# A change to a kernel

A Trainium2 kernel in raw Bass. Each change is traced through the code before it is run; then its result is given, and at the end why.

## The inputs

The reference program's inputs, by name, type and shape:

~~~text
x: float32 [1, 128, 256]
ctx_1024: float32 [1, 12544, 256]
mask_BxSxS2_bf0: bool [1, 128, 12544]
L0_xattn_Wq: float32 [256, 256]
L0_xattn_bq: float32 [256]
L0_xattn_Wk: float32 [256, 256]
L0_xattn_bk: float32 [256]
L0_xattn_Wv: float32 [256, 256]
L0_xattn_bv: float32 [256]
L0_attn_Wqvk: float32 [256, 768]
L0_attn_Wo: float32 [256, 256]
L0_ffn_w_gate: float32 [768, 256]
L0_ffn_w_up: float32 [768, 256]
L0_ffn_w_down: float32 [256, 768]
~~~

## The kernel

This version passes the check below. Parts that the changes do not touch are left out, as marked.

~~~python
import concourse.bass as bass
from concourse import mybir
from contextlib import ExitStack
H = 16
HD = 16
D = H * HD
Q = 128
SK = 12544
F = 768
P = 128
DC = D // P
KT = SK // P
T = 7
NB = KT // T
BK = T * P
HK = BK // 2
HT = H // DC
PR = H // 2
SLOTS = 3
STRIDE = SLOTS + 1
SR = 96
VW = HD + 1
TILE_ROWS = P // 4
PAIR_ROWS = P // 2
MAX_ROWS = (32, 96)
NG = H // 2
PIECES = 4
UP = (6, 8)
# ... lines 29 to 34 stand in the diff
               ("k", 1, 0), None, ("v", 2), None, ("k", 1, 1), None, ("v", 3), None)
ROOT_GUESS = 1597463007.0
LEAST = -3.0e38
# ... lines 38 to 44 left out
LAG = NG // 2
# ... lines 46 to 51 left out
WARM = (14, 10, 7, 8, 9, 13, 6, 2)
def perceiver_layer(nc: bass.Bass, x_d, ctx_d, maskn_d, maskt_d, wqn_d, wqr_d, bqn_d, bqr_d, wk_d, bk_d, wv_d, bv_d,
                    wqvk_d, wo_d, wgate_d, wup_d, wdown_d, eye_d, headmask_d, pairmask_d, causal_d, out_d):
# ... lines 55 to 62 stand in the diff
        def sb(name, shape, dt=f32):
            return enter(nc.sbuf_tensor(name, shape, dt))
        def sem(name):
            return enter(nc.semaphore(name))
        early = sb("early", [P, 2 * DC * BK + 3 * BK + 2 * T * H * VW])
        ctx_t = early[:, 0:DC * BK]
        staged = early[:, DC * BK:DC * BK + BK].bitcast(bf16).rearrange("p (b h k) -> p b h k", b=2, h=2)
        running_at, o2 = DC * BK + BK, DC * BK + BK + H * HK // 2
        running = early[:, running_at:o2].bitcast(bf16).rearrange("p (h k) -> p h k", h=H)
        v_new = early[:, o2:o2 + 2 * T * H * VW].rearrange("p (b t h w) -> p b t h w", b=2, t=T, h=H)
# ... lines 73 to 83 stand in the diff
        probs = [area[:, n * UP[0] * 2 * Q:(UP[0] + n * UP[1]) * 2 * Q] for area in (middle, late) for n in range(2)]
# ... lines 85 to 91 stand in the diff
        w_hi = sb("w_hi", [P, 2, DC, D], f32r)
        w_lo = sb("w_lo", [P, 2, DC, D], f32r)
        wqvk = sb("wqvk", [P, DC, 3 * D])
# ... lines 95 to 97 left out
        bk = sb("bk", [P, DC])
        bv = sb("bv", [P, D])
        eye = sb("eye", [P, P])
# ... lines 101 to 109 left out
        mask_b = sb("mask_b", [P, 2, BK], bf16)
# ... lines 111 to 115 left out
        xt = sb("xt", [P, DC, Q])
        block_max = sb("block_max", [P, H, 4])
        row_max, run_max = block_max[:, :, 2], block_max[:, :, 3]
        peak = sb("peak", [P, 2])
        stats = sb("stats", [P, 24])
# ... lines 121 to 126 stand in the diff
        w_scale = sb("w_scale", [P, WN // BLOCK])
        w_rec = sb("w_rec", [P, WN // BLOCK])
        ps_a = enter(nc.psum_tensor("ps_a", [P, 7, 512], f32))
        ps_k = enter(nc.psum_tensor("ps_k", [P, 512], f32))
        ps_v = ps_a[:, 6, :]
        UNIT_BANK = (0, UP[0] // 2)
        attended = ps_k[:, :]
        ps_x = ps_a[:, 4, :]
        flipped_banks = (ps_a[:, 4, :], ps_a[:, 5, :], ps_v, ps_k[:, :])
# ... lines 136 to 138 left out
        bk_in, bv_in, causal_in, attn_w_in, ffn_w_in = (
            sem(n) for n in ("bk_in", "bv_in", "causal_in", "attn_w_in", "ffn_w_in"))
        mask_all_in = [sem(f"mask_all_in{i}") for i in range(2)]
        first_in = [sem(f"first_in{i}") for i in range(2)]
        ctx_in = [sem(f"ctx_in{i}") for i in range(2)]
        mask_in = [sem(f"mask_in{i}") for i in range(2)]
        mask_t_in = [sem(f"mask_t_in{i}") for i in range(2)]
# ... lines 146 to 152 stand in the diff
            sem(n) for n in ("consts_set", "row_mask_clear", "rows_ready", "x3_ready", "bias_ready", "eye_spread"))
        ctx_hi_ready, ctx_split, w_split = sem("ctx_hi_ready"), sem("ctx_split"), sem("w_split")
        shared_scored = sem("shared_scored")
# ... lines 156 to 161 stand in the diff
        scored, exp_done, prob_slots_free = (sem(n) for n in ("scored", "exp_done", "prob_slots_free"))
        q_ready, q_projected, q_copied, q_spread = sem("q_ready"), sem("q_projected"), sem("q_copied"), sem("q_spread")
        normed, transposed, transposed_copied = sem("normed"), sem("transposed"), sem("transposed_copied")
# ... lines 165 to 178 left out
        rows_rounded, gate_scale_ready, gate_shifted = sem("rows_rounded"), sem("gate_scale_ready"), sem("gate_shifted")
        last_scale_ready, part_shifted, part_ready, down_done, result_ready = (
            sem(n) for n in ("last_scale_ready", "part_shifted", "part_ready", "down_done", "result_ready"))
# ... lines 182 to 187 stand in the diff
        down_wt = down_w[:, :].rearrange("p (t o) -> p t o", t=FT)
        q2_split = late[:, 0:2 * D].rearrange("p (e m q) -> p e m q", e=2, m=DC)
        k2_t = late[:, H * Q:H * Q + DC * Q].rearrange("p (m k) -> p m k", m=DC)
        v2_sb = late[:, 2304:2304 + H * VW].rearrange("p (h w) -> p h w", h=H)
# ... lines 192 to 194 left out
        qr = v_in[:, 0:PR * Q].rearrange("p (a q) -> p a q", a=PR)
        qh = v_in[:, PR * Q:2 * PR * Q].rearrange("p (a q) -> p a q", a=PR)
# ... lines 197 to 199 left out
        def first_piece(tile, n):
            c, half = n % 2, slice(n // 2 * HK, (n // 2 + 1) * HK)
            return tile[:, c, half]
        def group_heads(u):
            m, e, n = u // 4, u // 2 % 2, u % 2
            rows = ((2, 3), (0, 1)) if n == 0 else ((0, 1), (2, 3))
# ... lines 206 to 217 left out
        def max_rows(ab, part):
            row, a = MAX_ROWS[ab], part * PR // 2
# ... lines 220 to 226 left out
        def _(sp):
            sp.dma_start(x0[:], x_d).then_inc(x_in, 16)
            sp.dma_start(eye[:], eye_d).then_inc(eye_in, 16)
            sp.dma_start(w_kv[:, 0:DC * D], wk_d.rearrange("p c n -> p (c n)")).then_inc(wk_in, 16)
            for n in range(2):
                half = slice(n * HK, (n + 1) * HK)
                sp.dma_start(ctx_t.rearrange("p (c k) -> p c k", c=DC)[:, :, half], ctx_d[0][:, :, half]).then_inc(first_in[n], 16)
            sp.dma_start(w_kv[:, DC * D:], wv_d.rearrange("p c n -> p (c n)")).then_inc(wv_in, 16)
            sp.dma_start(wqn[:], wqn_d).then_inc(wqn_in, 16)
            sp.dma_start(bk[:], bk_d).then_inc(bk_in, 16)
            sp.dma_start(bqn[:], bqn_d).then_inc(bq_in, 16)
            sp.dma_start(head_mask[:], headmask_d).then_inc(masks_in, 16)
            for n in range(2):
                blocks = slice(n * NB // 2, (n + 1) * NB // 2)
                sp.dma_start(mask_all.rearrange("p (b k) -> p b k", b=NB)[:, blocks, :],
                             maskn_d[blocks].rearrange("b p k -> p b k")).then_inc(mask_all_in[n], 16)
            sp.dma_start(causal[:], causal_d).then_inc(causal_in, 16)
            sp.wait_ge(row_mask_clear, 1)
            for slot in range(1, STRIDE):
                sp.dma_start(row_mask[slot::STRIDE, 0:2], pairmask_d[0:2 * HD, :]).then_inc(rows_in, 16)
            sp.dma_start(row_mask[SLOTS::STRIDE, 2:4], pairmask_d[0:2 * HD, :]).then_inc(rows_in, 16)
            sp.dma_start(ctx_bufs[1], ctx_d[1]).then_inc(ctx_in[1], 16)
            sp.dma_start(bv[:], bv_d).then_inc(bv_in, 16)
            sp.dma_start(wqvk[:], wqvk_d).then_inc(attn_w_in, 16)
            sp.dma_start(wo[:], wo_d).then_inc(attn_w_in, 16)
            def load(s, par):
                sp.wait_ge(ctx_split, (s - 1) * PIECES)
# ... lines 254 to 286 stand in the diff
                store_values(NB - 2 + par, par)
# ... lines 288 to 325 stand in the diff
            def split_context(s, par, first):
                for n in range(PIECES):
                    pool.wait_ge(ctx_hi_ready, s * PIECES + n + 1)
                    if not first:
                        pool.wait_ge(run_taken, (s - 2) * NG + LAG + 2 * n)
                    c, half = n // 2, slice(n % 2 * HK, (n % 2 + 1) * HK)
                    nc.gpsimd.tensor_tensor(ctx_lo[:, par, c, half], ctx_bufs[par][:, c * BK:(c + 1) * BK][:, half],
                                            ctx_hi[:, par, c, half].bitcast(f32), ALU.subtract).then_inc(ctx_split, 1)
            def load_rows(s, par, first):
                if not first:
                    pool.wait_ge(mask_in[par], (s - par) * 8)
                    pool.wait_ge(max_scored, (s - 1) * NG)
                pool.dma_start(mask_b[:, par, :], maskn_d[s].bitcast(u8)).then_inc(mask_in[par], 16)
            def spread_queries(ab):
                nc.gpsimd.tensor_scalar(q_stack[:, :, ab, :], qr, row_mask[:, ab:ab + 1], 1.0, ALU.mult,
                                        ALU.mult).then_inc(q_spread, 1)
                nc.gpsimd.tensor_scalar(qh, qr, row_mask[:, 2 + ab:3 + ab], 1.0, ALU.mult, ALU.mult).then_inc(q_spread, 1)
                pool.wait_ge(q_spread, 4 * ab + 1)
                nc.gpsimd.tensor_scalar(q_stack[:, :, ab, :], q_stack[:, :, ab, :].bitcast(f32), row_mask[:, 4:5], 1.0,
                                        ALU.mult, ALU.mult).then_inc(q_spread, 1)
                pool.wait_ge(q_spread, 4 * ab + 3)
                nc.gpsimd.tensor_tensor(q_stack[:, :, ab, :], q_stack[:, :, ab, :].bitcast(f32), qh,
                                        ALU.add).then_inc(q_spread, 1)
                pool.wait_ge(q_spread, 4 * ab + 4)
# ... lines 350 to 352 left out
            pool.wait_ge(ctx_split, PIECES)
# ... lines 354 to 360 left out
            for n, (fill, value) in enumerate(fills[-2:]):
                nc.gpsimd.memset(fill, value).then_inc(consts_set, 1)
                pool.wait_ge(consts_set, len(fills) - 1 + n)
            split_context(3, 1, False)
            load_rows(3, 1, False)
            with pool.Fori(2, NB // 2) as i:
                split_context(i * 2, 0, False)
                load_rows(i * 2, 0, False)
                split_context(i * 2 + 1, 1, False)
# ... lines 370 to 376 stand in the diff
                pool.dma_start(mask_b[:, b, :], maskt_d[b].bitcast(u8)).then_inc(mask_t_in[b], 16)
            with pool.Fori(1, NB // 2) as i:
                for par in range(2):
                    b = i * 2 + par
                    pool.wait_ge(mask_t_in[par], i * 16)
                    pool.wait_ge(scored, (b - 1) * UNITS)
                    pool.dma_start(mask_b[:, par, :], maskt_d[b].bitcast(u8)).then_inc(mask_t_in[par], 16)
        @block.scalar
        def _(act):
            def high_piece(s, par, n):
                c, half = n // 2, slice(n % 2 * HK, (n % 2 + 1) * HK)
                act.wait_ge(ctx_in[par], s * 8 + par * 8)
                nc.scalar.copy(ctx_hi[:, par, c, half], ctx_bufs[par][:, c * BK:(c + 1) * BK][:, half]).then_inc(ctx_hi_ready, 1)
# ... lines 390 to 392 left out
            def high_weights(part, arrived):
                act.wait_ge(arrived, 16)
                nc.scalar.copy(w_hi[:, part].rearrange("p c n -> p (c n)"),
                               w_kv[:, part * DC * D:(part + 1) * DC * D]).then_inc(w_high, 1)
            act.wait_ge(consts_set, 6)
            nc.scalar.activation(stats[:, 20:21], magic[:, 0:1], ACT.Sqrt)
            act.wait_ge(eye_in, 16)
            nc.scalar.copy(eye_4.rearrange("p (n s) -> p n s", s=STRIDE),
                           eye[:, :].unsqueeze(2).to_broadcast([P, P, STRIDE])).then_inc(eye_spread, 1)
# ... lines 402 to 404 left out
            for n in range(PIECES):
                act.wait_ge(first_in[n // 2], 16)
                nc.scalar.copy(first_piece(ctx_hi[:, 0], n), first_piece(ctx_bufs[0].rearrange("p (c k) -> p c k", c=DC), n)
                               ).then_inc(ctx_hi_ready, 1)
            high_weights(1, wv_in)
            act.wait_ge(bk_in, 16)
            def evacuate_keys(s, par, m, n, first):
# ... lines 412 to 418 stand in the diff
                tiles = V_TILES[k]
                nc.scalar.copy(v_new[:, par, tiles[0]:tiles[-1] + 1, :, 0:HD],
                               ps_v[:, 0:len(tiles) * D].rearrange("p (t h d) -> p t h d", t=len(tiles), h=H)
                               ).then_inc(v_evacuated, 1)
            def copy_scores(s, u):
                act.wait_ge(max_scored, s * NG + u + 1)
                if isinstance(s, int) and s == 0:
                    nc.scalar.copy(copied_rows(u), pair_scores(u, 0)).then_inc(run_taken, 1)
                else:
                    act.wait_ge(run_taken, s * NG + u - 1)
                    nc.scalar.copy(staged[:, u % 2], pair_scores(u, 0)).then_inc(max_copied, 1)
            def evacuate(s, par, first=False, ahead=2):
                if not (isinstance(s, int) and s < 2):
                    act.wait_ge(max_scored, (s - 1) * NG)
                    act.wait_ge(v_stored[par], (s - par) * 8)
                for slot, work in enumerate(PROJECTIONS):
# ... lines 435 to 439 left out
                    if work[0] == "v":
                        evacuate_values(s, par, work[1])
                        if first and work[1] == 0:
                            nc.scalar.mul(big_eye[:], eye[:], BIG).then_inc(eyes_set, 1)
                            nc.scalar.copy(eye_b[:], eye[:]).then_inc(eyes_set, 1)
# ... lines 445 to 452 left out
                    else:
                        evacuate_keys(s, par, work[1], work[2], isinstance(s, int) and s < 2)
                        if first and slot == 0:
                            act.wait_ge(bq_in, 16)
                            nc.scalar.mul(bqs[:], bqn[:], HD ** -0.5).then_inc(bias_ready, 1)
                            act.wait_ge(bias_ready, 1)
                            act.wait_ge(q_projected, 1)
                            for m in range(DC):
                                nc.scalar.activation(x3[:, m * Q:(m + 1) * Q], ps_a[:, 1, m * Q:(m + 1) * Q], ACT.Identity,
                                                     bias=bqs[:, m:m + 1], scale=HD ** -0.5).then_inc(x3_ready, 1)
# ... lines 463 to 485 left out
            for par in range(2):
                act.wait_ge(v_stored[par], 16 * NB // 2)
            with act.Fori(0, NB // 2) as i:
                for u in range(2 * UNITS):
                    n = i * 2 * UNITS + u
                    act.wait_ge(scored, n + 1)
                    act.wait_ge(prob_slots_free, n + 1)
                    width = len(GROUPS[u % UNITS]) * 2 * Q
                    nc.scalar.activation(probs[u % SLOTS_P][:, 0:width],
                                         ps_a[:, UNIT_BANK[u % 2]:UNIT_BANK[u % 2] + UP[u % 2] // 2, :].rearrange("p a n -> p (a n)"),
                                         ACT.Exp).then_inc(exp_done, 1)
# ... lines 497 to 502 left out
            nc.scalar.copy(v2_sb[:, :, 0:HD], ps_a[:, 5, 0:D].rearrange("p (h d) -> p h d", h=H)).then_inc(v2_copied, 1)
# ... lines 504 to 511 left out
            nc.scalar.copy(xt[:, :, :].rearrange("p c q -> p (c q)"), ps_k[:, 0:D]).then_inc(transposed_copied, 1)
# ... lines 513 to 523 left out
            nc.scalar.activation(up_q, up_q, ACT.Identity, bias=magic[:, 1:2]).then_inc(up_unshifted, 1)
# ... lines 525 to 536 left out
        def _(dve):
            steps = [0]
            def link(instruction):
                steps[0] += 1
                instruction.then_inc(dve_steps, 1)
                dve.wait_ge(dve_steps, steps[0])
# ... lines 543 to 559 left out
            def low_piece(n):
                dve.wait_ge(ctx_hi_ready, n + 1)
                nc.vector.tensor_tensor(first_piece(ctx_lo[:, 0], n), first_piece(ctx_bufs[0].rearrange("p (c k) -> p c k", c=DC), n),
                                        first_piece(ctx_hi[:, 0], n).bitcast(f32), ALU.subtract).then_inc(ctx_split, 1)
            def low_weights(part):
                dve.wait_ge(w_high, part + 1)
                nc.vector.tensor_tensor(w_lo[:, part].rearrange("p c n -> p (c n)"), w_kv[:, part * DC * D:(part + 1) * DC * D],
                                        w_hi[:, part].rearrange("p c n -> p (c n)").bitcast(f32),
                                        ALU.subtract).then_inc(w_split, 1)
# ... lines 569 to 572 left out
            dve.wait_ge(bk_in, 16)
            def low_keys(s, par, m, n):
                half = slice(n * HK, (n + 1) * HK)
# ... lines 576 to 583 stand in the diff
            low_piece(3)
            dve.wait_ge(masks_in, 16)
            link(nc.vector.tensor_reduce(parity_mask[:], head_mask[:, :].rearrange("p (j e) -> p e j", e=2), AX.X, ALU.max))
            dve.wait_ge(x3_ready, DC)
            nc.vector.tensor_tensor(q_pair[:, :, :, :].rearrange("p e m q -> p e (m q)"),
                                    x3[:, :].unsqueeze(1).to_broadcast([P, 2, D]),
                                    parity_mask[:, :].unsqueeze(2).to_broadcast([P, 2, D]), ALU.mult).then_inc(q_ready, 1)
# ... lines 591 to 598 left out
            dve.wait_ge(rows_in, 16 * STRIDE)
            link(nc.vector.tensor_tensor(row_mask[:, 4:6], row_mask[:, 0:4:2], row_mask[:, 1:4:2], ALU.add))
            link(nc.vector.tensor_scalar(row_mask[:, 5:6], row_mask[:, 5:6], -2.0, None, ALU.mult))
            nc.vector.tensor_tensor(row_mask[:, 4:5], row_mask[:, 4:5], row_mask[:, 5:6], ALU.add).then_inc(rows_ready, 1)
            dve.wait_ge(flag_summed, 1)
            nc.vector.tensor_scalar(flag_i[0:1, 0:1], ps_a[0:1, 3, 0:1], 0.0, None, ALU.is_gt).then_inc(flag_ready, 1)
            def maximum(s, par, u):
                known = isinstance(s, int)
                dve.wait_ge(max_scored, s * NG + u + 1)
                nc.vector.tensor_reduce(block_max[:, 2 * u:2 * u + 2, par], pair_scores(u, 1), AX.X, ALU.max).then_inc(max_taken, 1)
                if not (known and s == 0):
                    if u % LAG == 0:
                        dve.wait_ge(run_taken, (s - 1) * NG + LAG + u)
                    dve.wait_ge(max_copied, (s - 1) * NG + u + 1)
                    nc.vector.tensor_tensor(copied_rows(u), copied_rows(u), staged[:, u % 2], ALU.max).then_inc(run_taken, 1)
            def fold_block_maxima(s, par):
                dve.wait_ge(max_taken, s * NG + NG)
                dve.wait_ge(row_max_ready, s + 1)
                nc.vector.tensor_tensor(row_max, row_max, block_max[:, :, par], ALU.max).then_inc(row_max_ready, 1)
# ... lines 618 to 624 stand in the diff
                    if u == NG - 1:
                        fold_block_maxima(s - 1, 1 - par)
            step(0, 0, range(H - 2 * LAG, H, 2))
            step(1, 1)
            with dve.Fori(1, NB // 2) as i:
                step(i * 2, 0)
                step(i * 2 + 1, 1)
            for u in range(LAG, NG):
                maximum(NB - 1, 1, u)
            dve.wait_ge(run_taken, NB * NG)
            dve.wait_ge(max_taken, NB * NG)
            dve.wait_ge(row_max_ready, NB)
            width = HK // 2
            while width >= HK // 16:
                link(nc.vector.tensor_tensor(running[:, :, 0:width], running[:, :, 0:width], running[:, :, width:2 * width],
                                             ALU.max))
                width //= 2
            link(nc.vector.tensor_reduce(run_max, running[:, :, 0:2 * width], AX.X, ALU.max))
            nc.vector.tensor_reduce(neg_max[:], block_max[:, :, :], AX.X, ALU.max,
                                    negate=True).then_inc(row_max_ready, 1)
            dve.wait_ge(q_spread, 8)
# ... lines 646 to 655 stand in the diff
            link(nc.vector.tensor_scalar(w_raw, w_raw, MAGIC, MAGIC, ALU.add, ALU.subtract))
            link(nc.vector.tensor_scalar(w_raw, w_raw, 7.0, -8.0, ALU.min, ALU.max))
            link(nc.vector.tensor_tensor(w_blocks, w_blocks, scale_b, ALU.mult))
            link(nc.vector.transpose(down_w[:], w_raw[:, 2 * DC * F:]))
            link(nc.vector.transpose(w_raw[:, 2 * DC * F:], w_raw[:, DC * F:2 * DC * F]))
            nc.vector.transpose(w_raw[:, DC * F:2 * DC * F], w_raw[:, 0:DC * F]).then_inc(weights_ready, 1)
            dve.wait_ge(bv_in, 16)
            link(nc.vector.tensor_tensor(x1[:], x0[:], bv[:], ALU.add))
            dve.wait_ge(prob_slots_free, NB * UNITS + SLOTS_P)
            for half in range(2):
# ... lines 666 to 677 left out
            nc.vector.tensor_tensor(q2_split.rearrange("p e m q -> p e (m q)"),
                                    ps_a[:, 4, 0:D].unsqueeze(1).to_broadcast([P, 2, D]),
                                    parity_mask[:, :].unsqueeze(2).to_broadcast([P, 2, D]), ALU.mult).then_inc(q2_copied, 1)
            for j in range(4):
                dve.wait_ge(self_scored, 1)
                nc.vector.tensor_reduce(self_max[:, 4 * j:4 * j + 4], ps_a[:, j, :].rearrange("p (n k) -> p n k", n=4),
                                        AX.X, ALU.max, negate=True).then_inc(self_max_ready, 1)
            for half in range(2):
                dve.wait_ge(self_attended, half + 1)
# ... lines 687 to 698 left out
            nc.vector.tensor_copy(xt[:, :, :].rearrange("p c q -> p (c q)"), ps_k[:, 0:D]).then_inc(wv_copied, 1)
# ... lines 700 to 723 left out
            nc.vector.tensor_scalar(turned_rows, turned_rows, MAGIC, small[:, 8:9], ALU.subtract, ALU.mult).then_inc(rows_rounded, 1)
# ... lines 725 to 734 left out
            nc.vector.tensor_scalar(gate_q, gate_q, MAGIC, small[:, 8:9], ALU.subtract, ALU.mult).then_inc(gate_ready, 1)
# ... lines 736 to 742 left out
            nc.vector.tensor_tensor_reduce(hidden, sig, gate_size, 1.0, 0.0, ALU.mult, ALU.max, peak[:, 0:1]).then_inc(peak_ready, 1)
# ... lines 744 to 746 left out
            nc.vector.tensor_scalar(small[:, 14:15], small[:, 8:9], small[:, 12:13], None, ALU.mult).then_inc(both_scales_ready, 1)
# ... lines 748 to 750 left out
            nc.vector.tensor_tensor_reduce(hidden, hidden, up_q, 1.0, 0.0, ALU.mult, ALU.max, peak[:, 0:1]).then_inc(peak_ready, 1)
            dve.wait_ge(signs_taken, 2)
            nc.vector.tensor_tensor(gate_sign, gate_sign, up_sign, ALU.mult).then_inc(signs_ready, 1)
            scales(5, 1, 8).then_inc(last_scale_ready, 1)
            dve.wait_ge(last_scale_ready, 1)
            for n, part in enumerate(TILE_PARTS):
                at = slice(part.start * Q, part.stop * Q)
# ... lines 758 to 764 left out
                link(nc.vector.tensor_scalar(columns, columns, MAGIC + 32767.0, MAGIC, ALU.min, ALU.subtract))
                nc.vector.tensor_tensor(columns, columns, gate_sign[:, at], ALU.mult).then_inc(part_ready, 1)
            dve.wait_ge(down_done, 1)
            nc.vector.scalar_tensor_tensor(x3[:], ps_k[:, 0:D], small[:, 8:9], x2[:], ALU.mult, ALU.add).then_inc(result_ready, 1)
        @block.tensor
        def _(pe):
            part_pairs = ((w_hi, ctx_hi), (w_hi, ctx_lo), (w_lo, ctx_hi))
            terms = [(w, part, c) for w, part in part_pairs for c in range(DC)]
# ... lines 773 to 779 stand in the diff
                    last = nc.tensor.matmul(ps_k[:, 0:HK], w[:, 0, c, m * P:(m + 1) * P],
                                            part[:, par, c, n * HK:(n + 1) * HK], start=(k == 0), stop=(k == len(terms) - 1))
                last.then_inc(k_projected, 1)
            def project_values(s, par, k):
                if not (isinstance(s, int) and s == 0 and k == 0):
# ... lines 785 to 790 left out
            def project(s, par, slot):
                work = PROJECTIONS[slot]
# ... lines 793 to 798 left out
            def score_for_max(s, par, u, masked):
                m, n = u // 4, u % 2
                if u % LAG == 0:
                    pe.wait_ge(hi_ready, (s * DC + m + 1) * 2)
# ... lines 803 to 806 left out
                opening = isinstance(s, int) and s * NG + u - 1 < NG
                if opening and s * NG + u > 0:
                    pe.wait_ge(run_taken, s * NG + u)
                if not opening:
                    pe.wait_ge(max_copied, (s - 1) * NG + u)
                if not (opening and s * NG + u < 2):
                    pe.wait_ge(max_taken, s * NG + u - 1)
                keys = slice(n * HK, (n + 1) * HK)
                outs = []
                for w, part in enumerate(group_heads(u)):
# ... lines 817 to 823 stand in the diff
                        last = nc.tensor.matmul(out, big_eye[:], mask_b[:, par, keys], start=False, stop=True,
                                                skip_group_check=True)
                last.then_inc(max_scored, 1)
            def keep_clock(bank, count):
                for _ in range(count):
                    nc.tensor.matmul(bank, zeros_b[:, 0:P], zeros_b[:], start=True, stop=True)
            pe.wait_ge(consts_set, 1)
# ... lines 831 to 848 left out
            pe.wait_ge(ctx_split, PIECES)
# ... lines 850 to 865 left out
            def attend(masked):
                pe.wait_ge(q_ready, 1)
                pe.wait_ge(eyes_set, 2)
                def slots(s, par, which):
                    for slot in which:
                        project(s, par, slot)
                        of_last, u = scored_in(slot)
                        score_for_max(s - of_last, (1 - par) if of_last else par, u, masked)
                def step(s, par):
                    pe.wait_ge(ctx_split, (s + 1) * PIECES)
                    slots(s, par, range(0, H, 2))
# ... lines 877 to 888 stand in the diff
                columns = [head for u in range(NG) for _, head in group_heads(u)[1]]
                for h in range(H):
                    last = nc.tensor.matmul(ps_a[MAX_ROWS[h % 2]:MAX_ROWS[h % 2] + 1, 3 + h // 4, (h % 4) * Q:(h % 4 + 1) * Q], neg_max[:, columns.index(h):columns.index(h) + 1], eye_b[:],
                                            start=True, stop=True)
                    if h % 4 == 3:
                        last.then_inc(max_rows_ready, 1)
                nc.tensor.matmul(attended, zeros_b[:, 0:P], zeros_b[:], start=True, stop=True,
# ... lines 896 to 908 stand in the diff
                        if opening and t == 0 and a % (PR // 2) == 0:
                            pe.wait_ge(first_rows_set, a // (PR // 2) + 1)
                            pe.wait_ge(second_rows_set, a // (PR // 2) + 1)
                        for ab in range(2):
                            bank, at = cell(u, k, ab)
                            if UP[u % 2] == 6 and (k, ab) == (4, 1):
# ... lines 915 to 966 stand in the diff
                    last = nc.tensor.transpose(ps_x[:, c * P:(c + 1) * P], sums_sb[:, c * P:(c + 1) * P], eye[:])
                last.then_inc(sums_turned, 1)
                def turn_rows(nth):
                    pe.wait_ge(normed, nth)
                    for c in range(DC):
                        last = nc.tensor.transpose(ps_k[:, c * Q:(c + 1) * Q], xn[:, c * P:(c + 1) * P], eye[:])
                    last.then_inc(transposed, 1)
                for j in range(4):
                    nc.tensor.matmul(ps_a[:, j, :], big_eye[:], causal_b[:, :].unsqueeze(1).to_broadcast([P, 4, Q]),
# ... lines 976 to 993 left out
                def self_scores(banks, flipped):
                    for m in range(DC):
                        for e in range(2):
                            for j in range(4):
                                rows = slice(j * TILE_ROWS, (j + 1) * TILE_ROWS)
                                q, keys = q2_split[rows, e, m, :], k2_t[rows, m, :]
# ... lines 1000 to 1014 left out
                def lower(j):
                    pe.wait_ge(self_max_ready, j + 1)
                    for n in range(4):
                        at = 4 * j + n
# ... lines 1019 to 1087 left out
def kernel(x, ctx_1024, mask_BxSxS2_bf0, L0_xattn_Wq, L0_xattn_bq, L0_xattn_Wk, L0_xattn_bk, L0_xattn_Wv, L0_xattn_bv,
# ... lines 1089 to 1102 left out
    rows = np.arange(P)
# ... lines 1104 to 1128 left out
    for name, a in arrays.items():
        a = np.ascontiguousarray(a)
        inputs[f"in_{name}"] = a
        args.append(nc.dram_tensor(f"in_{name}", a.shape, mybir.dt.from_np(a.dtype), kind="ExternalInput").ap())
# ... lines 1133 to 1136 left out
~~~

## The check

Each version is built for the chip and then run in the instruction-level simulator with its race detector on. The run must end, and the outputs must be finite and agree with the reference within bounds. A version can fail by a data race, a semaphore race, a deadlock, NaN or inf, wrong values, a read of memory that it has not written, or a refusal by the build. The simulator fills memory that was never written with NaN and refuses most reads of bytes that still belong to an earlier tile.

## Change 1, to the kernel above

~~~diff
--- before.py
+++ after.py
@@ -29,6 +29,8 @@
 GROUPS = [range(g + w * UP[0], g + UP[0] + w * UP[1]) for g in range(0, T * PR, sum(UP)) for w in range(2)]
 UNITS = len(GROUPS)
 SLOTS_P = 4
+BUFS = 3
+WHOLE = 2
 V_TILES = [range(t, min(t + 2, T)) for t in range(0, T, 2)]
 NV = len(V_TILES)
 PROJECTIONS = (("k", 0, 0), None, ("v", 0), None, ("k", 0, 1), None, ("v", 1), None,
@@ -55,8 +57,8 @@
     f32, f32r, bf16 = mybir.dt.float32, mybir.dt.float32r, mybir.dt.bfloat16
     i32, u8 = mybir.dt.int32, mybir.dt.uint8
     ALU, ACT, AX = mybir.AluOpType, mybir.ActivationFunctionType, mybir.AxisListType
-    k_hi_d = nc.dram_tensor("k_hi_scratch", [NB, DC, P, BK], f32, kind="Internal").ap()
-    k_lo_d = nc.dram_tensor("k_lo_scratch", [NB, DC, P, BK], f32, kind="Internal").ap()
+    k_d = nc.dram_tensor("k_scratch", [NB, DC, P, BK], f32, kind="Internal").ap()
+    k_lo_d = nc.dram_tensor("k_lo_scratch", [WHOLE, DC, P, BK], f32, kind="Internal").ap()
     v_d = nc.dram_tensor("v_scratch", [NB, P, T * H * VW], f32, kind="Internal").ap()
     with ExitStack() as stack_of_contexts:
         enter = stack_of_contexts.enter_context
@@ -73,11 +75,14 @@
         WN = 3 * DC * F
         w_raw = early[:, 0:WN]
         late = early[:, WN:WN + 4096]
-        ctx_bufs = (ctx_t, sb("ctx_b", [P, DC * BK])[:, :])
-        k_hi = sb("k_hi", [P, 2, DC, BK], f32r)
-        k_lo = sb("k_lo", [P, DC, BK], f32r)
-        k_stack = sb("k_stack", [P, 2, PR, BK], f32r)
-        ctx_parts = k_stack[:, 1, :, :].rearrange("p (b c l) k -> p b c l k", b=2, c=2)
+        with nc.sbuf_tensor("raw_stacks", [P, BUFS, PR, BK], f32) as raw_stacks:
+            third = raw_stacks[:, 2].rearrange("p a k -> p (a k)")
+        stacks = sb("stacks", [P, BUFS, PR, BK], f32r)
+        k_full = third[:, 0:2 * DC * BK].rearrange("p (b m k) -> p b m k", b=2, m=DC)
+        k_upper = third[:, 0:2 * DC * BK].bitcast(bf16).rearrange("p (b m k h) -> p b m k h", b=2, m=DC, h=2)[:, :, :, :, 1]
+        ctx_bufs = (ctx_t, third[:, 2 * DC * BK:3 * DC * BK])
+        k_lo = third[:, 3 * DC * BK:].rearrange("p (m k) -> p m k", m=DC)
+        ctx_parts = stacks[:, 1, :, :].rearrange("p (b c l) k -> p b c l k", b=2, c=2)
         ctx_hi, ctx_lo = ctx_parts[:, :, 0], ctx_parts[:, :, 1]
         middle = sb("middle", [P, 4 * 8 * Q])
         mask_all = middle[:, 0:SK // 4].bitcast(i32)
@@ -85,7 +90,7 @@
         v_in = sb("v_in", [P, 2 * T * H * VW])
         v_ring = v_in[:, :].rearrange("p (b t h w) -> p b t h w", b=2, t=T, h=H)
         w_kv = v_in[:, 2 * PR * Q:2 * PR * Q + 2 * DC * D]
-        q_pair = sb("q_pair", [P, 2, DC, Q], f32r)
+        q_pair = sb("q_pair", [P, 2, DC, Q], bf16)
         q_stack = sb("q_stack", [P, PR, 2, Q], f32r)
         down_w = sb("down_w", [P, FT * D])
         wqn = sb("wqn", [P, DC, D])
@@ -121,6 +126,8 @@
         small = sb("small", [P, 16])
         parity_mask = sb("parity_mask", [P, 2])
         magic = sb("magic", [P, 3])
+        slot_is = sb("slot_is", [P, STRIDE])
+        hi_sign = sb("hi_sign", [P, 1])
         self_max = sb("self_max", [P, H], bf16)
         flag_f = sb("flag_f", [P, 2])
         flag_i = sb("flag_i", [1, 1], i32)
@@ -146,7 +153,7 @@
         hi_stored = [[sem(f"hi_stored{i}{m}") for m in range(DC)] for i in range(2)]
         lo_stored = [sem(f"lo_stored{m}") for m in range(DC)]
         v_stored = [sem(f"v_stored{i}") for i in range(2)]
-        stack_in = [sem(f"stack_in{i}") for i in range(2)]
+        stack_in = [[sem(f"stack_in{i}{m}") for m in range(DC)] for i in range(BUFS)]
         v_back = [sem(f"v_back{i}") for i in range(2)]
         out_stored = sem("out_stored")
         consts_set, row_mask_clear, rows_ready, x3_ready, bias_ready, eye_spread = (
@@ -156,6 +163,7 @@
         max_copied, run_taken = sem("max_copied"), sem("run_taken")
         k_projected, v_projected, v_evacuated = (sem(n) for n in ("k_projected", "v_projected", "v_evacuated"))
         hi_ready, lo_ready = sem("hi_ready"), sem("lo_ready")
+        rounded, stack_split = sem("rounded"), sem("stack_split")
         max_scored, max_taken = sem("max_scored"), sem("max_taken")
         row_max_ready, max_rows_ready = sem("row_max_ready"), sem("max_rows_ready")
         first_rows_set, second_rows_set = sem("first_rows_set"), sem("second_rows_set")
@@ -182,6 +190,7 @@
         gate_size_ready, signs_taken, signs_ready = sem("gate_size_ready"), sem("signs_taken"), sem("signs_ready")
         dve_steps = sem("dve_steps")
         s_probs_t = middle[:, H * Q:2 * H * Q].rearrange("p (j n q) -> p j n q", j=4, n=4)
+        signed = [w[:, :, :, :].rearrange("p a c n -> p (a c n)")[:, 0:BK] for w in (w_hi, w_lo)]
         w_blocks = w_raw.rearrange("p (n b) -> p n b", b=BLOCK)
         ffn_wt = w_raw[:, DC * F:].rearrange("p (w c o) -> p w c o", w=2, c=DC)
         eye_4 = down_w[:, 0:STRIDE * P]
@@ -254,33 +263,38 @@
                 sp.dma_start(ctx_bufs[par], ctx_d[s]).then_inc(ctx_in[par], 16)
             def store_keys(s, par, m):
                 sp.wait_ge(hi_ready, (s * DC + m + 1) * 2)
-                sp.dma_start(k_hi_d[s, m], k_hi[:, par, m, :].bitcast(f32)).then_inc(hi_stored[par][m], 16)
-                sp.wait_ge(lo_ready, (s * DC + m + 1) * 2)
-                sp.dma_start(k_lo_d[s, m], k_lo[:, m, :].bitcast(f32)).then_inc(lo_stored[m], 16)
+                sp.dma_start(k_d[s, m], k_full[:, par, m, :]).then_inc(hi_stored[par][m], 16)
+                if isinstance(s, int) and s < WHOLE:
+                    sp.wait_ge(lo_ready, (s * DC + m + 1) * 2)
+                    sp.dma_start(k_lo_d[s, m], k_lo[:, m, :]).then_inc(lo_stored[m], 16)
             def store_values(s, par):
                 sp.wait_ge(v_evacuated, s * NV + NV)
                 sp.dma_start(v_d[s], v_new[:, par].rearrange("p t h w -> p (t h w)")).then_inc(v_stored[par], 16)
-            with sp.Fori(1, NB // 2) as i:
+            def move(s, par):
+                load(s + 2, par)
+                store_keys(s, par, 0)
+                store_keys(s, par, 1)
+                store_values(s, par)
+            for s in range(WHOLE):
+                move(s, s)
+            with sp.Fori(WHOLE // 2, NB // 2 - 1) as i:
                 for par in range(2):
-                    s = i * 2 - 2 + par
-                    load(s + 2, par)
-                    store_keys(s, par, 0)
-                    store_keys(s, par, 1)
-                    store_values(s, par)
-            def load_keys(b, par):
+                    move(i * 2 + par, par)
+            def load_keys(b):
                 for m in range(DC):
                     for slot in range(1, STRIDE):
-                        src = (k_lo_d if slot == 2 else k_hi_d)[b, m]
-                        sp.dma_start(k_stack[slot::STRIDE, par, m * PR // 2:(m + 1) * PR // 2, :].bitcast(f32),
-                                     src.rearrange("(p r) k -> r p k", r=2 * HD)).then_inc(stack_in[par], 16)
-            def load_values(b, par):
-                sp.dma_start(v_in[:, par * T * H * VW:(par + 1) * T * H * VW], v_d[b]).then_inc(v_back[par], 16)
+                        src = (k_lo_d if slot == 2 and b < WHOLE else k_d)[b, m]
+                        sp.dma_start(raw_stacks[slot::STRIDE, b % BUFS, m * PR // 2:(m + 1) * PR // 2, :],
+                                     src.rearrange("(p r) k -> r p k", r=2 * HD)).then_inc(stack_in[b % BUFS][m], 16)
+            def load_values(b):
+                sp.dma_start(v_in[:, b % 2 * T * H * VW:(b % 2 + 1) * T * H * VW], v_d[b]).then_inc(v_back[b % 2], 16)
             def wait_keys_stored(b):
                 for m in range(DC):
                     sp.wait_ge(hi_stored[b][m], 16)
                     sp.wait_ge(lo_stored[m], 16 * (b + 1))
             wait_keys_stored(0)
-            load_keys(0, 0)
+            sp.wait_ge(consts_set, 8)
+            load_keys(0)
             for par in range(2):
                 for m in range(DC):
                     store_keys(NB - 2 + par, par, m)
@@ -288,38 +302,38 @@
             sp.wait_ge(w_split, 2)
             sp.wait_ge(q_spread, 8)
             sp.wait_ge(v_stored[0], 16)
-            load_values(0, 0)
+            load_values(0)
             wait_keys_stored(1)
             sp.wait_ge(consts_set, 9)
-            load_keys(1, 1)
+            load_keys(1)
             sp.wait_ge(v_stored[1], 16)
-            load_values(1, 1)
+            load_values(1)
             for m in range(DC):
                 for par in range(2):
                     sp.wait_ge(hi_stored[par][m], 16 * NB // 2)
-                sp.wait_ge(lo_stored[m], 16 * NB)
             for par in range(2):
                 sp.wait_ge(v_stored[par], 16 * NB // 2)
-            sp.wait_ge(lo_ready, NB * DC * 2)
+            sp.wait_ge(ctx_split, NB * PIECES)
+            sp.wait_ge(max_scored, NB * NG)
+            load_keys(2)
             sp.wait_ge(row_max_ready, NB + 1)
             sp.dma_start(w_raw[:, 0:DC * F], wup_d).then_inc(ffn_w_in, 16)
             sp.dma_start(w_raw[:, DC * F:2 * DC * F], wgate_d).then_inc(ffn_w_in, 16)
             sp.dma_start(w_raw[:, 2 * DC * F:], wdown_d).then_inc(ffn_w_in, 16)
-            with sp.Fori(1, NB // 2) as i:
-                for par in range(2):
-                    b = i * 2 + par
+            for b in range(2, NB):
+                if b + 1 < NB:
                     sp.wait_ge(scored, (b - 1) * UNITS)
-                    load_keys(b, par)
-                    sp.wait_ge(prob_slots_free, (b - 1) * UNITS + SLOTS_P)
-                    load_values(b, par)
+                    load_keys(b + 1)
+                sp.wait_ge(prob_slots_free, (b - 1) * UNITS + SLOTS_P)
+                load_values(b)
             sp.wait_ge(out_stored, 16)
         @block.gpsimd
         def _(pool):
             fills = ((zeros_b[:], 0.0),
                      (v_new.rearrange("p b t h w -> p (b t h) w")[:, :, HD:VW], 1.0),
                      (ones_c[:], 1.0), (magic[:, 0:1], MAGIC), (magic[:, 1:2], -MAGIC), (magic[:, 2:3], EPS),
-                     (k_stack[:, 0, 0:PR // 2, :].bitcast(f32), 1.0),
-                     (k_stack[:, 0, PR // 2:, :].bitcast(f32), 1.0))
+                     (raw_stacks[:, 0, 0:PR // 2, :], 1.0),
+                     (raw_stacks[:, 0, PR // 2:, :], 1.0))
             for n, (fill, value) in enumerate(fills[:-2]):
                 nc.gpsimd.memset(fill, value).then_inc(consts_set, 1)
                 pool.wait_ge(consts_set, n + 1)
@@ -370,7 +384,7 @@
                 load_rows(i * 2 + 1, 1, False)
             pool.wait_ge(v_projected, NB * NV)
             pool.wait_ge(ctx_split, NB * PIECES)
-            nc.gpsimd.memset(k_stack[:, 1, :, :].bitcast(f32), 1.0).then_inc(consts_set, 1)
+            nc.gpsimd.memset(raw_stacks[:, 1, :, :], 1.0).then_inc(consts_set, 1)
             pool.wait_ge(max_scored, NB * NG)
             for b in range(2):
                 pool.wait_ge(mask_in[b], NB * 8)
@@ -412,7 +426,8 @@
                 act.wait_ge(k_projected, (s * DC + m) * 2 + n + 1)
                 if not first and n == 0:
                     act.wait_ge(hi_stored[par][m], (s - par) * 8)
-                nc.scalar.activation(k_hi[:, par, m, n * HK:(n + 1) * HK], ps_k[:, 0:HK], ACT.Identity,
+                keys = k_full[:, par, m, n * HK:(n + 1) * HK]
+                nc.scalar.activation(keys.bitcast(f32r) if first else keys, ps_k[:, 0:HK], ACT.Identity,
                                      bias=bk[:, m:m + 1]).then_inc(hi_ready, 1)
             def evacuate_values(s, par, k):
                 act.wait_ge(v_projected, s * NV + k + 1)
@@ -576,8 +591,8 @@
                 dve.wait_ge(hi_ready, (s * DC + m) * 2 + n + 1)
                 if n == 0 and not (isinstance(s, int) and s == 0):
                     dve.wait_ge(lo_stored[m], s * 16)
-                nc.vector.scalar_tensor_tensor(k_lo[:, m, half], ps_k[:, 0:HK], bk[:, m:m + 1],
-                                               k_hi[:, par, m, half].bitcast(f32), ALU.add,
+                nc.vector.scalar_tensor_tensor(k_lo[:, m, half].bitcast(f32r), ps_k[:, 0:HK], bk[:, m:m + 1],
+                                               k_full[:, par, m, half], ALU.add,
                                                ALU.subtract).then_inc(lo_ready, 1)
             low_keys(0, 0, 0, 0)
             low_piece(2)
@@ -618,7 +633,7 @@
             def step(s, par, slots=range(0, H, 2)):
                 for slot in slots:
                     work = PROJECTIONS[slot]
-                    if work[0] == "k":
+                    if work[0] == "k" and isinstance(s, int) and s < WHOLE:
                         low_keys(s, par, work[1], work[2])
                     of_last, u = scored_in(slot)
                     maximum(s - of_last, (1 - par) if of_last else par, u)
@@ -646,10 +661,34 @@
             for part in range(2):
                 dve.wait_ge(max_rows_ready, 2 * part + 2)
                 nc.vector.tensor_scalar(*max_rows(1, part), 1.0, None, ALU.mult).then_inc(second_rows_set, 1)
-            dve.wait_ge(ffn_w_in, 48)
+            link(nc.vector.tensor_reduce(slot_is[:], eye[:, :].rearrange("p (r s) -> p s r", s=STRIDE), AX.X, ALU.add))
+            link(nc.vector.tensor_scalar(hi_sign[:], slot_is[:, 2:3], -2.0, 1.0, ALU.mult, ALU.add))
+            link(nc.vector.tensor_tensor(hi_sign[:], hi_sign[:], slot_is[:, 0:1], ALU.subtract))
+            def arrived(b, m):
+                dve.wait_ge(stack_in[b % BUFS][m], b // BUFS * 48 + 48)
+            def round_row(b, a):
+                if a % (PR // 2) == 0:
+                    arrived(b, a // (PR // 2))
+                nc.vector.tensor_scalar(signed[a % 2], raw_stacks[:, b % BUFS, a, :], hi_sign[:], slot_is[:, 0:1],
+                                        ALU.mult, ALU.add).then_inc(rounded, 1)
+            def split_stack(b):
+                round_row(b, 0)
+                for a in range(PR):
+                    if a + 1 < PR:
+                        round_row(b, a + 1)
+                    dve.wait_ge(rounded, (b - WHOLE) * PR + a + 1)
+                    nc.vector.scalar_tensor_tensor(stacks[:, b % BUFS, a, :], raw_stacks[:, b % BUFS, a, :], slot_is[:, 2:3], signed[a % 2].bitcast(f32), ALU.mult,
+                                                   ALU.add).then_inc(stack_split, 1)
             scale_b = w_scale[:, :].unsqueeze(2).to_broadcast([P, WN // BLOCK, BLOCK])
             rec_b = w_rec[:, :].unsqueeze(2).to_broadcast([P, WN // BLOCK, BLOCK])
+            for m in range(DC):
+                arrived(1, m)
+            nc.vector.memset(peak[:], 0.0).then_inc(stack_split, PR)
+            split_stack(2)
+            dve.wait_ge(ffn_w_in, 48)
             link(nc.vector.tensor_reduce(w_scale[:], w_blocks, AX.X, ALU.max, apply_absolute_value=True))
+            for b in range(3, NB):
+                split_stack(b)
             link(nc.vector.tensor_scalar(w_scale[:], w_scale[:], 1.0 / 7.0, 1e-12, ALU.mult, ALU.max))
             link(nc.vector.reciprocal(w_rec[:], w_scale[:]))
             link(nc.vector.tensor_tensor(w_blocks, w_blocks, rec_b, ALU.mult))
@@ -773,7 +812,8 @@
             def project_keys(s, par, m, n):
                 very_first = isinstance(s, int) and s == 0 and m == 0 and n == 0
                 if not very_first:
-                    pe.wait_ge(lo_ready, (s * DC + m) * 2 + n)
+                    whole = isinstance(s, int) and s < WHOLE
+                    pe.wait_ge(lo_ready if whole else hi_ready, (s * DC + m) * 2 + n)
                 for k, (w, part, c) in enumerate(terms):
                     if very_first:
                         pe.wait_ge((ctx_hi_ready, ctx_split, w_split)[k // DC], c + 1 if k < 2 * DC else 1)
@@ -817,7 +857,7 @@
                     for at, (j, head) in enumerate(part):
                         rows = slice(j * TILE_ROWS, (j + 1) * TILE_ROWS)
                         outs.append(pair_scores(u, w)[:, at, :])
-                        last = nc.tensor.matmul(outs[-1], q_pair[rows, head % 2, m, :], k_hi[rows, par, m, keys],
+                        last = nc.tensor.matmul(outs[-1], q_pair[rows, head % 2, m, :], k_upper[rows, par, m, keys],
                                                 start=True, stop=not masked, skip_group_check=True)
                 if masked:
                     for out in outs:
@@ -877,12 +917,13 @@
                 score_for_max(0, 0, 0, masked)
                 slots(0, 0, range(H - 2 * LAG + 2, H, 2))
                 step(1, 1)
+                pe.wait_ge(lo_ready, WHOLE * DC * 2)
                 with pe.Fori(1, NB // 2) as i:
                     step(i * 2, 0)
                     step(i * 2 + 1, 1)
                 for u in range(LAG, NG):
                     score_for_max(NB - 1, 1, u, masked)
-                pe.wait_ge(lo_ready, NB * DC * 2)
+                pe.wait_ge(hi_ready, NB * DC * 2)
                 keep_clock(attended, WARM_FOLD)
                 pe.wait_ge(row_max_ready, NB + 1)
                 pe.wait_ge(v_evacuated, NB * NV)
@@ -896,13 +937,13 @@
                                  skip_group_check=True).then_inc(prob_slots_free, SLOTS_P)
                 pe.wait_ge(q_spread, 8)
                 pe.wait_ge(consts_set, 8)
-                def score(b_par, u, shared, opening=False):
+                def score(b, u, shared, opening=False):
                     base = UNIT_BANK[u % 2]
                     if masked:
                         places = [(cell(u, k, ab), g // PR) for k, g in enumerate(GROUPS[u]) for ab in range(2)]
                         for (bank, at), t in places:
                             nc.tensor.matmul(ps_a[:, base + bank, at * Q:(at + 1) * Q], big_eye[:],
-                                             mask_b[:, b_par, t * P:(t + 1) * P], start=(at == 0), stop=False,
+                                             mask_b[:, b % 2, t * P:(t + 1) * P], start=(at == 0), stop=False,
                                              skip_group_check=True)
                     for k, g in enumerate(GROUPS[u]):
                         t, a = divmod(g, PR)
@@ -915,52 +956,53 @@
                                 pe.wait_ge(shared_scored, shared)
                             half = slice(ab * PAIR_ROWS, (ab + 1) * PAIR_ROWS)
                             last = nc.tensor.matmul(ps_a[:, base + bank, at * Q:(at + 1) * Q],
-                                                    k_stack[half, b_par, a, t * P:(t + 1) * P], q_stack[half, a, ab, :],
+                                                    stacks[half, b % BUFS, a, t * P:(t + 1) * P], q_stack[half, a, ab, :],
                                                     start=not masked, stop=True, skip_group_check=True)
                             if UP[u % 2] == 6 and (k, ab) == (1, 0):
                                 last.then_inc(shared_scored, 1)
                     last.then_inc(scored, 1)
-                def add_up(b_par, u, slot):
+                def add_up(b, u, slot):
                     for k in range(2 * len(GROUPS[u])):
                         t, h = divmod(2 * GROUPS[u][0] + k, H)
                         j, c = h % 4, h // 4
                         bank, at = cell(u, k // 2, k % 2)
                         col = bank * 4 + at
-                        last = nc.tensor.matmul(attended[32 * j:32 * j + VW, c * Q:(c + 1) * Q], v_ring[:, b_par, t, h, :],
+                        last = nc.tensor.matmul(attended[32 * j:32 * j + VW, c * Q:(c + 1) * Q], v_ring[:, b % 2, t, h, :],
                                                 probs[slot][:, col * Q:(col + 1) * Q], start=False, stop=False,
                                                 skip_group_check=True)
                     last.then_inc(prob_slots_free, 1)
-                def arrive(b, par):
-                    pe.wait_ge(stack_in[par], (b - par) * 48 + 96)
+                def arrive(b, j):
+                    pe.wait_ge(stack_split, b * PR)
                     if masked:
-                        pe.wait_ge(mask_t_in[par], (b - par) * 8 + 16)
-                def two_blocks(i, final):
-                    for u in range(0, 2 * UNITS, 2):
-                        ending = final and u == 2 * UNITS - 2
+                        pe.wait_ge(mask_t_in[j % 2], (b - j % 2) * 8 + 16)
+                def blocks(first, count, final):
+                    for u in range(0, count * UNITS, 2):
+                        ending = final and u == count * UNITS - 2
                         for w in (u, u + 1):
                             if not ending:
-                                pe.wait_ge(exp_done, i * (2 * UNITS) + w + 1)
-                                nxt = (w + 2) % (2 * UNITS)
-                                if nxt == 0:
-                                    arrive(i * 2 + 2, 0)
-                                if nxt == UNITS:
-                                    pe.wait_ge(consts_set, 9)
-                                    arrive(i * 2 + 1, 1)
-                                score(nxt // UNITS, nxt % UNITS, i * UNITS + w // 2 + 2)
+                                pe.wait_ge(exp_done, first * UNITS + w + 1)
+                                j, unit = divmod(w + 2, UNITS)
+                                if unit == 0:
+                                    arrive(first + j, j)
+                                score(j, unit, first * (UNITS // 2) + w // 2 + 2)
                         if u % UNITS == 0:
-                            pe.wait_ge(v_back[u // UNITS], i * 16 + 16)
+                            pe.wait_ge(v_back[u // UNITS % 2], (first + u // UNITS - u // UNITS % 2) * 8 + 16)
                         for w in (u, u + 1):
                             if ending:
-                                pe.wait_ge(exp_done, i * (2 * UNITS) + w + 1)
+                                pe.wait_ge(exp_done, first * UNITS + w + 1)
                             add_up(w // UNITS, w % UNITS, w % SLOTS_P)
-                arrive(0, 0)
+                for m in range(DC):
+                    pe.wait_ge(stack_in[0][m], 48)
+                if masked:
+                    pe.wait_ge(mask_t_in[0], 16)
                 score(0, 0, 1, True)
                 score(0, 1, 1, True)
                 for _ in range(WARM_PASS):
                     nc.tensor.matmul(attended, zeros_b[:, 0:P], zeros_b[:], start=False, stop=False, skip_group_check=True)
-                with pe.Fori(0, NB // 2 - 1) as i:
-                    two_blocks(i, False)
-                two_blocks(NB // 2 - 1, True)
+                period = 2 * BUFS
+                with pe.Fori(0, NB // period) as i:
+                    blocks(i * period, period, False)
+                blocks(NB // period * period, NB % period, True)
             def finish():
                 for c in range(4):
                     pe.wait_ge(sums_copied, c // 2 + 1)
~~~

### Trace

1. Hunks in order.
- `BUFS = 3`, `WHOLE = 2` added.
- DRAM: `k_d` replaces `k_hi_d`; `k_lo_d` holds 2 blocks.
- SBUF: `raw_stacks` (f32) opens and closes in a `with`; `stacks` (f32r) follows. `k_full`, `k_upper`, `ctx_bufs[1]`, `k_lo` are views of `raw_stacks[:, 2]`; `ctx_parts` is `stacks[:, 1]`.
- `q_pair` becomes bf16.
- `slot_is`, `hi_sign` added.
- `stack_in` becomes 3×2 semaphores.
- `rounded`, `stack_split` added.
- `signed`: views of `w_hi`, `w_lo`.
- SP first pass: `move`; low keys stored for s < 2; `load_keys` writes `raw_stacks`; wait on `consts_set` 8.
- SP second pass unrolled, keys one block ahead; Pool fills `raw_stacks[:, 0]`.
- Pool memset of `raw_stacks[:, 1]`.
- ACT evacuates keys into `k_full`.
- `low_keys` reads `k_full`.
- `low_keys` runs only for s < 2.
- DVE: `round_row`, `split_stack`, a memset that adds 8 to `stack_split`.
- `project_keys` waits on `hi_ready` for s ≥ 2.
- The max matmul reads `k_upper`.
- PE waits `lo_ready` 8 and `hi_ready` 56.
- `score` takes b.
- `score` reads `stacks`; `arrive` and `blocks` rewritten with period 6.

2. Space. Removed: 7168 + 14336 + 7168 + 57344 = 86016 bytes a partition. `stacks` is 3·8·896·4 = 86016 bytes. The equality shows the intent that `stacks` takes the bytes `raw_stacks` just released. `third` has 7168 elements: 3584 + 1792 + 1792, an exact fit. `signed` needs 896 of 1024 elements.

3. Operands. The max matmul has bf16 `q_pair` and bf16 `k_upper`, starting 2 bytes into a word with step 2. The Trainium skill, "SBUF — State Buffer", requires a start at a multiple of the element size, and 2 satisfies that. All changed DMAs are f32 to f32, so SP casts nothing. The DVE's two SBUF inputs in `split_stack` both start at partition 0.

4. `ps_k` in the first pass. For s = 0, 1 PE waits `lo_ready` up to (1·2+1)·2+1 = 7. Then `pe.wait_ge(lo_ready, WHOLE * DC * 2)` asks 8, and DVE makes 2·2·2 = 8 increments. For s = 2, m = 0, n = 0 PE waits `hi_ready` 8, and for s = 13, m = 1, n = 1 it waits 55. ACT is then the only reader of the bank. ACT's overwrite of `k_full[:, 0]` at s = 2 follows `k_projected` 9, hence `lo_ready` 8, and `hi_stored` 16. The bank and the keys are ordered.

5. SP first pass. `move` covers s = 0, 1, then i = 1..5 gives s = 2..11, with loads up to block 13; 12 and 13 are stored afterwards. `lo_stored[m]` ends at 32, which `wait_keys_stored(1)` asks. `load_keys(2)` overwrites `third` after `hi_stored` 112, `ctx_split` 56 and `max_scored` 112; with `lo_stored` 32 these cover every reader of its views.

6. `stack_in`. Each [buffer][m] gets 3 DMAs, 48 a block. DVE waits b//3·48 + 48: 48 for b = 1 and 2, 96 for b = 3, 240 for b = 13. Could the next load add early? `load_keys(b + 1)` waits `scored` (b−1)·8, with UNITS = 8. At b = 2 that is 8: block 0, owner of buffer 0, is scored. At b = 12 it is 88: block 10, buffer 1 = 13 % 3. The scoring of that block followed the earlier wait on the same semaphore, so each value is met by one set of increments.

7. `stack_split`. The memset gives 8 after block 1 arrives, and `arrive(1)` asks 8. `split_stack(2)` brings 16 = 2·8, block 13 brings 104 = 13·8. The removed `pe.wait_ge(consts_set, 9)` is carried by SP's wait before `load_keys(1)`, then `arrived(1, m)`, then the memset's increment.

8. `blocks`. Two trips of 6 blocks, then first = 12, count = 2. 6 is a multiple of 2 and 3, so j % 3 and j % 2 match the real block; 48 units is a multiple of `SLOTS_P`. `v_back` for block 7 (first 6, j 1) asks 6·8 + 16 = 64, the fourth load on parity 1. `shared` is first·4 + w//2 + 2, equal to the old i·8 form at first = 2i. A cycle? Block 3's split needs `scored` 8, which needs only blocks 0 and 1 and the max rows that DVE sets beforehand. SP issues the FFN weights before its wait on `scored`, so `ffn_w_in` 48 arrives.

9. Values. `hi_sign` is 0, +1, −1, +1 for slots 0..3. Slot 2 gives raw − round(raw), slots 1 and 3 give round(raw), slot 0 gives stale·0 + 1, with finite stale data in buffer 2. This is the old stack layout. The row maximum now comes from truncated keys and bf16 queries and serves as a shift.

10. Neighbours on DVE. `w_hi` and `w_lo` are overwritten after `max_rows_ready`, raised by matmuls later than every projection; the Trainium skill, "TensorE: Matmul & The Clock Gate", states that matmuls end in program order. Within `split_stack` the order is round 0, round 1, wait `rounded` 1, split 0 (reads `signed[0]`), round 2 (writes `signed[0]`). No wait on `stack_split` stands between that read and that write. This is a possible same-engine race, first met in block 2.

11. Who writes `stacks[:, 0]` under that name before PE reads it? The fills are `(raw_stacks[:, 0, 0:PR // 2, :], 1.0)` and its twin. `load_keys(0)` writes `raw_stacks[slot::STRIDE, 0, ...]`. `split_stack` is the only printed writer of buffer 0 as `stacks`, and first at b = 3. Yet `score(0, 0, 1, True)` reads `stacks[half, 0, a, 0:128]` after `stack_in[0][m]` 48. Every byte read was last written through `raw_stacks`, a tensor whose `with` closed before `stacks` was allocated. If the two share addresses, these bytes still belong to the earlier tensor, and the simulator refuses such a read. If they did not share, `stacks[:, 0]` would be unwritten and SBUF use would rise by 86016 bytes. Pool and ACT lines are partly left out; no changed line of theirs adds a write to `stacks[:, 0]`.

12. The pattern recurs. Block 1 reads `stacks[:, 1]`, last written by the `raw_stacks` memset and DMAs. At b = 5, `round_row` reads slot-0 partitions of `raw_stacks[:, 2]`, last written as `stacks` in block 2. First-pass reads stay within one name: `ctx_parts` as `stacks`, `third` as `raw_stacks`.

13. Weighing. Counts and cross-engine orders close. The read in step 11 happens on every schedule. It needs only the max rows, while the possible race of step 10 sits behind three links and the arrival of blocks 1 and 2. A refusal by the build of `raw_stacks` used after its `with` cannot be decided from the printed lines. The run is expected to stop at the first `score` matmul, on a read of `stacks[:, 0]` that holds another tensor's data.

Verdict before the run: it reads memory that it has not written, or goes out of bounds (chance of passing: 22 in 100).

### Result

The version read memory that it had not written, or went out of bounds.

~~~text
RuntimeError: Attempt to read data for sbuf tensor stacks (id: 8) accessed memory that's potentially conflicting with
  - raw_stacks (line 78, 
~~~

## Trying a fix

Steps 11 and 12 found this fault: the message refuses a read through `stacks` (id 8) of bytes that conflict with `raw_stacks`, and is cut after its line 78. A repair has to put both names on one tensor, since data passes between them in both directions.

~~~diff
--- before.py
+++ after.py
@@ -76,7 +76,7 @@
         w_raw = early[:, 0:WN]
         late = early[:, WN:WN + 4096]
-        with nc.sbuf_tensor("raw_stacks", [P, BUFS, PR, BK], f32) as raw_stacks:
-            third = raw_stacks[:, 2].rearrange("p a k -> p (a k)")
         stacks = sb("stacks", [P, BUFS, PR, BK], f32r)
+        raw_stacks = stacks[:, :, :, :].bitcast(f32)
+        third = raw_stacks[:, 2].rearrange("p a k -> p (a k)")
         k_full = third[:, 0:2 * DC * BK].rearrange("p (b m k) -> p b m k", b=2, m=DC)
         k_upper = third[:, 0:2 * DC * BK].bitcast(bf16).rearrange("p (b m k h) -> p b m k h", b=2, m=DC, h=2)[:, :, :, :, 1]
~~~

`raw_stacks` becomes an f32 view of `stacks`, so each handover stays within one tensor; addresses and the 86016 bytes are unchanged. The removed `k_stack` was filled through the same kind of view. New is that ACT writes unrounded f32 keys into a tensor that f32r matmuls read, which the build may refuse. The reuse of `signed` from step 10 may also show now. The cure is direct, but these two risks weigh heavily. Chance of passing: 56 in 100.

The patched version was refused by the build.

~~~text
DOES NOT COMPILE: [INTERNAL_ERROR] [NCC_INLA001] Unhandled exception with message: === BIR verification failed ===
Reason: Instruction output is consumed by FP32r matmult I-1956 but is not rounded to FP32r
Instruction: I-70
Opcode: DMACopy
Instruction Source: (DMACopy: I-70)Source Kernel "kernel:"File "kernel.py",line 257
Output index: 0
Argument AP:
Access Pattern: [[21504,128],[1,1792]]
Offset: 17920
Memory Location: {stacks}@SB<0,56832>(128x86016)#Internal DebugInfo: <stacks||[128, 3, 8, 896]>
~~~

### A second try, on top of the first

The first patch removed the refused read but fell short: the build rejects I-70, the `ctx_bufs[1]` load. Its offset 17920 is 2·7168 + 3584 and its length 1792, inside `stacks[:, 2]`; by the message f32r matmul I-1956 consumes this output in `stacks`. Raw data therefore needs its own tensor, and every handover needs a write under the reader's name. DVE must rewrite blocks 0 and 1 from `raw_stacks` into `stacks`, and PE must await both. From block 3 on, `round_row` also reads slot-0 partitions last written as `stacks`, as step 12 says, so SP has to load slot 0 too. Buffers 0 and 1 then reach 48 + 64·(b//3), buffer 2 reaches 64 + 64·(b//3). The reuse of `signed` in step 10 gets its wait.

~~~diff
--- before.py
+++ after.py
@@ -76,7 +76,7 @@
         w_raw = early[:, 0:WN]
         late = early[:, WN:WN + 4096]
+        with nc.sbuf_tensor("raw_stacks", [P, BUFS, PR, BK], f32) as raw_stacks:
+            third = raw_stacks[:, 2].rearrange("p a k -> p (a k)")
         stacks = sb("stacks", [P, BUFS, PR, BK], f32r)
-        raw_stacks = stacks[:, :, :, :].bitcast(f32)
-        third = raw_stacks[:, 2].rearrange("p a k -> p (a k)")
         k_full = third[:, 0:2 * DC * BK].rearrange("p (b m k) -> p b m k", b=2, m=DC)
         k_upper = third[:, 0:2 * DC * BK].bitcast(bf16).rearrange("p (b m k h) -> p b m k h", b=2, m=DC, h=2)[:, :, :, :, 1]
@@ -283,5 +283,5 @@
             def load_keys(b):
                 for m in range(DC):
-                    for slot in range(1, STRIDE):
+                    for slot in range(1 if b < WHOLE else 0, STRIDE):
                         src = (k_lo_d if slot == 2 and b < WHOLE else k_d)[b, m]
                         sp.dma_start(raw_stacks[slot::STRIDE, b % BUFS, m * PR // 2:(m + 1) * PR // 2, :],
@@ -666,8 +666,9 @@
             link(nc.vector.tensor_tensor(hi_sign[:], hi_sign[:], slot_is[:, 0:1], ALU.subtract))
             def arrived(b, m):
-                dve.wait_ge(stack_in[b % BUFS][m], b // BUFS * 48 + 48)
+                dve.wait_ge(stack_in[b % BUFS][m], b // BUFS * 64 + (48 if b % BUFS < WHOLE else 64))
             def round_row(b, a):
                 if a % (PR // 2) == 0:
                     arrived(b, a // (PR // 2))
+                dve.wait_ge(stack_split, b * PR + a - 1)
                 nc.vector.tensor_scalar(signed[a % 2], raw_stacks[:, b % BUFS, a, :], hi_sign[:], slot_is[:, 0:1],
                                         ALU.mult, ALU.add).then_inc(rounded, 1)
@@ -682,7 +683,8 @@
             scale_b = w_scale[:, :].unsqueeze(2).to_broadcast([P, WN // BLOCK, BLOCK])
             rec_b = w_rec[:, :].unsqueeze(2).to_broadcast([P, WN // BLOCK, BLOCK])
-            for m in range(DC):
-                arrived(1, m)
-            nc.vector.memset(peak[:], 0.0).then_inc(stack_split, PR)
+            for b in range(WHOLE):
+                for m in range(DC):
+                    arrived(b, m)
+                nc.vector.tensor_scalar(stacks[:, b, :, :], raw_stacks[:, b, :, :], 1.0, None, ALU.mult).then_inc(stack_split, PR)
             split_stack(2)
             dve.wait_ge(ffn_w_in, 48)
@@ -973,5 +975,5 @@
                     last.then_inc(prob_slots_free, 1)
                 def arrive(b, j):
-                    pe.wait_ge(stack_split, b * PR)
+                    pe.wait_ge(stack_split, (b + 1) * PR)
                     if masked:
                         pe.wait_ge(mask_t_in[j % 2], (b - j % 2) * 8 + 16)
@@ -992,6 +994,5 @@
                                 pe.wait_ge(exp_done, first * UNITS + w + 1)
                             add_up(w // UNITS, w % UNITS, w % SLOTS_P)
-                for m in range(DC):
-                    pe.wait_ge(stack_in[0][m], 48)
+                pe.wait_ge(stack_split, PR)
                 if masked:
                     pe.wait_ge(mask_t_in[0], 16)
~~~

Raw writes stay outside the tensor that f32r matmuls read, and each read now finds bytes last written under its own name. `stack_split` reaches 16 after the two copies and (b + 1)·8 after block b, which `arrive` asks. Copying rounded values again changes nothing, and space is unchanged. Open risks are that the simulator tracks the two names more coarsely than by last writer, or a count missed on a left-out line. Chance of passing: 68 in 100.

The patched version passed the check.

The run confirms that the refused read and the build's refusal are gone (not run on a chip). For the ownership fault the patch only satisfies the check: the two DVE copies write the same values back to the same bytes under the name `stacks`, and the slot-0 loads bring in data that is multiplied by 0. The cost is two whole-buffer DVE copies, a slot-0 load per half from block 2 on and a wait of PE for DVE before block 0. Its wait in `round_row` was not tested alone, and block 2's slot-0 load is unneeded, since `third` was last written raw. The first try's "has to put both names on one tensor" is false: the passing version keeps two. "Raw data therefore needs its own tensor" is too wide: the build named only I-70, and `k_stack` took f32 loads. "as step 12 says" misquotes: step 12 names b = 5; the new copies move it to b = 3.

## Why change 1 failed

The first rule comes from the check and the message: most reads are refused where the bytes were last written under another tensor's name. The original kernel wrote `k_stack` through `.bitcast(f32)`, under one name.

The second fault showed once both names were one tensor. Here the build requires that the output of the context load, which an f32r matmul consumes, is rounded to f32r; the message states this for that load. Before the change `ctx_b` was a tensor of its own, so its raw load never touched a tensor that f32r matmuls read. The original f32 loads into `k_stack` built.

Only the checker objects to the first read: `consts_set` 8 and `stack_in[0][m]` 48 order the writes before it, so a chip would read the intended bytes (not run).

The trace in hindsight. Step 11 decided it, on the aliasing that step 2 inferred from equal sizes. The printed part of the message names the two tensors but not the instruction; that the first `score` matmul is the one refused is read from the code. It assumed no write as `stacks` in left-out Pool and ACT lines.

Step 13's "It needs only the max rows" is false: that matmul also waits on `q_spread` 8, `consts_set` 8 and `stack_in[0][m]` 48. The ranking is unaffected. Step 8's list for `scored` 8 is also wrong: that count is reached before `arrive` asks for block 1, and it also needs `exp_done` 6 and `v_back[0]` 16; no cycle follows.

Step 13's build doubt is settled: the patched version uses `raw_stacks` and `third` after the `with`, and it builds and runs. It also closes step 10's possible race, by the wait on `stack_split` in `round_row`. Whether the check flags the unguarded form is not known, since no run tested it.

To carry over. When a change allocates one SBUF tensor over a released one to get a second dtype, check for every read which name last wrote those bytes. A `.bitcast` view of one tensor keeps writer and reader under one name, but the build may then refuse unrounded data in a tensor that f32r matmuls read. Where two names stay, most handovers need a write under the reader's name to pass the simulator's check.
